# A change to a kernel

A Trainium2 kernel in raw Bass. Each change is traced through the code before it is run; then its result is given, and at the end why.

## The inputs

The reference program's inputs, by name, type and shape:

~~~text
x: float32 [6250, 96]
src: int32 [200000]
dst: int32 [200000]
edge_attr_32: float32 [200000, 32]
L0_gnn_W: float32 [96, 96]
L0_gnn_att_src: float32 [4, 24]
L0_gnn_att_dst: float32 [4, 24]
L0_gnn_gat_bias: float32 [96]
L0_gnn_proj_W: float32 [96, 96]
L0_gnn_proj_b: float32 [96]
L0_gnn_ln_g: float32 [96]
L0_gnn_ln_b: float32 [96]
L1_gnn_W1_msg: float32 [96, 96]
L1_gnn_W1_edge: float32 [32, 96]
L1_gnn_W1_root: float32 [96, 96]
L1_gnn_b1: float32 [96]
L1_gnn_W2_msg: float32 [96, 96]
L1_gnn_W2_edge: float32 [32, 96]
L1_gnn_W2_root: float32 [96, 96]
L1_gnn_b2: float32 [96]
L2_gnn_W1_l: float32 [96, 96]
L2_gnn_b1: float32 [96]
L2_gnn_W1_r: float32 [96, 96]
L2_gnn_W2_l: float32 [96, 96]
L2_gnn_b2: float32 [96]
L2_gnn_W2_r: float32 [96, 96]
L3_gnn_W1: float32 [96, 96]
L3_gnn_b1: float32 [96]
L3_gnn_W2: float32 [96, 96]
L3_gnn_b2: float32 [96]
L3_gnn_W3: float32 [96, 96]
L3_gnn_b3: float32 [96]
~~~

## The kernel

This version passes the check below. Parts that the changes do not touch are left out, as marked.

~~~python
from contextlib import ExitStack
import concourse.bass as bass
from concourse import mybir
P = 128
NODES = 6250
EDGES = 200000
DIM = 96
HEADS = 4
HDIM = DIM // HEADS
EDGE_DIM = 32
NB = -(-NODES // P)
NPAD = NB * P
LAST = NODES - (NB - 1) * P
GB = 7
NG = NB // GB
S = 8
T = -(-EDGES // (P * 2 * S)) * 2 * S
EPAD = P * T
ITERS = T // (2 * S)
SLOTS = 2 * ITERS
SAMPLES = 7
RUN = T // SAMPLES
assert RUN * SAMPLES == T
HW = HDIM + 1
SW = HEADS * HW
W0 = SW + HEADS
BIG = 1e30
OUT_COLS = 256
BF = 2 * P
GN = 8
GROUPS = NPAD // GN
BG = P // GN
TILES = EPAD // BF
STEPS = TILES + GROUPS
CS = 4
HALF = STEPS // 2
CW = GN * NB
BLOCK = BG * CW
TRASH = NB * P * BG
ROW_BYTES = 2 * CW
CH = 392
CHUNKS = STEPS // CH
TB_TILES = 7
assert HALF == CS * 2 * ITERS and CHUNKS * CH == STEPS and CW == CH
def tile_blocks(c):
    low, high = max(0, c * CH - GROUPS), min(TILES, (c + 1) * CH - 1)
    return range(low // P, high // P + 1)
# ... lines 48 to 52 left out
ALU = mybir.AluOpType
ACT = mybir.ActivationFunctionType
AX = mybir.AxisListType
ATT, PROJ, MAX1, MAX2, MEAN1, MEAN2, GCN1, GCN2, GCN3 = range(9)
PHASE_COLS = [W0 + HEADS, DIM] + [2 * DIM] * 4 + [DIM] * 3
PASS_OF_PHASE = {ATT: 0, MAX1: 1, MAX2: 2, MEAN1: 3, MEAN2: 4, GCN1: 5, GCN2: 6, GCN3: 7}
GATHER_PASSES = 3
MAX_PASSES = (1, 2)
EARLY, LATE = slice(0, NB - GB), slice(NB - GB, NB)
TABLE_ITERS = 13
RING = 4
LAPS = SLOTS // RING
assert LAPS * RING == SLOTS
K9 = S + 1
AD_FIRST = 14 * S
COLUMNS_SLOT = 12
PIECES_FROM = 4
SPLIT_BITS, SPLIT_MULT, SPLIT_SHIFT = 5, 2675, 17
assert all(((e >> SPLIT_BITS) * SPLIT_MULT) >> SPLIT_SHIFT == e // T for e in range(EPAD + 1))
def out_group_base(phase, kind):
    n = 0
    for f in range(9):
        if f == phase and kind == "rows":
            return n
        n += NG
        if PASS_OF_PHASE.get(f, GATHER_PASSES) < GATHER_PASSES:
            if f == phase:
                return n
            n += NG
def build(nc, x, src, dst, dst_before, src_tiles, dst_tiles, edge_attr, att_W, att_src, att_dst, gat_bias, proj_WT, proj_b, ln_g, ln_b,
# ... lines 83 to 85 left out
    def sb(name, shape, dt=F32):
        return ctx.enter_context(nc.sbuf_tensor(name, shape, dt))
    def sem(name):
        return ctx.enter_context(nc.semaphore(name))
    table0 = nc.dram_tensor("table0", (NPAD, W0), F32, kind="Internal").ap()
    table = nc.dram_tensor("table", (NPAD, DIM), F32, kind="Internal").ap()
    hist0 = nc.dram_tensor("hist0", (EPAD, W0), F32, kind="Internal").ap()
    hist = nc.dram_tensor("hist", (EPAD, DIM), F32, kind="Internal").ap()
    counts16 = nc.dram_tensor("counts16", ((NB + 1) * P * BG, CW), BF16, kind="Internal").ap()
    counts = nc.dram_tensor("counts", ((NB + 1) * P * BG, CW), F32, kind="Internal").ap()
    step_cols = nc.dram_tensor("step_cols", (P, 5, STEPS), F32, kind="Internal").ap()
    step_rows = nc.dram_tensor("step_rows", (1, STEPS), I32, kind="Internal").ap()
    ad_nodes = nc.dram_tensor("ad_nodes", (NPAD, HEADS), F32, kind="Internal").ap()
    ad_starts = nc.dram_tensor("ad_starts", (EPAD, HEADS), F32, kind="Internal").ap()
    last_row = nc.dram_tensor("last_row", (NPAD,), F32, kind="Internal").ap()
    start_row = nc.dram_tensor("start_row", (NPAD + 1,), F32, kind="Internal").ap()
    psX = ctx.enter_context(nc.psum_tensor("psX", [P, 1024], F32))
    psB = ctx.enter_context(nc.psum_tensor("psB", [P, 512], F32))
    weights = psB[:, 0:HEADS * K9].rearrange("p (h k) -> p h k", h=HEADS)
    X = sb("X", [P, NB, DIM])
    CG = sb("CG", [P, 4 * S * W0 + NB * DIM])
    C = CG[:, 4 * S * W0:].rearrange("p (b w) -> p b w", w=DIM)
    TB = sb("TB", [P, NB * W0])
    TB0 = TB[:, :].rearrange("p (b w) -> p b w", w=W0)
    TBW = TB[:, 0:NB * DIM].rearrange("p (b w) -> p b w", w=DIM)
    EG = sb("EG", [P, NB * W0])
    EG0 = EG[:, :].rearrange("p (b w) -> p b w", w=W0)
    EGW = EG[:, 0:NB * DIM].rearrange("p (b w) -> p b w", w=DIM)
    ARENA = sb("ARENA", [P, T * HEADS])
    AD = ARENA[:, :].rearrange("p (t h) -> p t h", h=HEADS)
    ROWB = ARENA[:, 0:NPAD]
    R = ARENA[:, 0:NB * DIM].rearrange("p (b w) -> p b w", w=DIM)
    CQ = ARENA[:, 0:NB * W0].rearrange("p (b w) -> p b w", w=W0)
    SEL16 = sb("SEL16", [P, NPAD], BF16)[:, :]
    SCR = sb("SCR", [P, 400])
    BUF = sb("BUF", [P, 6 * T])
    SRC = BUF[:, 0:T].bitcast(I32)
    reset, same = BUF[:, T:2 * T], BUF[:, 2 * T:3 * T]
    BEYOND = BUF[:, 2 * T:6 * T].bitcast(BF16).rearrange("p (s n) -> p s n", s=2)
    STAGE = BUF[:, 3 * T:3 * T + 2 * 5 * CH].rearrange("p (s a k) -> p s a k", s=2, a=5)
    EA = BUF[:, 2 * T:2 * T + 4 * P].rearrange("p (s a m) -> p s a m", s=2, a=2)
    ring0 = 2 * T + 4 * P
    RHS = BUF[:, ring0:ring0 + CS * CW].bitcast(BF16).rearrange("p (j a c) -> p j a c", j=CS, a=2)
    LO = BUF[:, ring0 + CS * CW:ring0 + CS * (CW + P)].bitcast(BF16).rearrange("p (j a c) -> p j a c", j=CS, a=2)
    ring1 = ring0 + CS * (CW + P)
    ACC = BUF[:, ring1:ring1 + CS * CW // 2].bitcast(BF16).rearrange("p (j c) -> p j c", j=CS)
    ring2 = ring1 + CS * CW // 2
    LOW = BUF[:, ring2:ring2 + 2 * CS * P].bitcast(BF16).rearrange("p (s j a c) -> p s j a c", s=2, j=CS, a=2)
    FAR = BUF[:, ring2 + 2 * CS * P:ring2 + 3 * CS * P].bitcast(BF16).rearrange("p (j a c) -> p j a c", j=CS, a=2)
    CNT16 = BUF[:, :].bitcast(BF16).rearrange("p (r c) -> p r c", r=3)
    CNT = BUF[:, 0:BLOCK]
    NOUGHT = BUF[:, BLOCK:BLOCK + 3 * DIM]
# ... lines 138 to 140 left out
    STEP = EG[:, 0:5 * HALF].rearrange("p (a k) -> p a k", a=5)
    ADDR = EG[0:1, 5 * HALF:6 * HALF].bitcast(I32)
    ROWS0 = CG[:, 0:RING * S * W0].rearrange("p (r k w) -> p r k w", r=RING, k=S)
    ROWSW = CG[:, 0:RING * S * DIM].rearrange("p (r k w) -> p r k w", r=RING, k=S)
    G = CG[:, 0:2 * S * W0].rearrange("p (s w) -> p s w", s=2)
    H = CG[:, 2 * S * W0:4 * S * W0].rearrange("p (s w) -> p s w", s=2)
    PARTS = CG[:, 0:NB * 3 * DIM // 2].bitcast(BF16).rearrange("p (b w) -> p b w", w=3 * DIM)
    MOST = SEL16[:, 0:BLOCK]
    Q_REST = SCR[:, 0:W0]
    Q_PARTS = SCR[:, W0:W0 + 3 * W0 // 2].bitcast(BF16).rearrange("p (a w) -> p a w", a=3)
# ... lines 151 to 155 left out
    terms = sb("terms", [P, 2, HEADS, K9])
    maxima = sb("maxima", [P, 1 + HEADS * K9])
    max9 = maxima[:, 1:].rearrange("p (h k) -> p h k", k=K9)
    EX = sb("EX", [P, 2, 2, HEADS, K9])
    reset_heads = sb("reset_heads", [P, 2, HEADS, K9])
    WR = sb("WR", [DIM + 1, 9, 2 * DIM])
    WE = sb("WE", [P, 2, 4, DIM])
# ... lines 163 to 166 left out
    XTQ = sb("XTQ", [P, 2 * GB * P])
    XT = XTQ[0:DIM + 1, 0:2 * GB * P].rearrange("k (j m) -> k j m", j=2)
    STG = sb("STG", [P, 2 * GB * DIM])
    state_cols = [STG[:, 0:SW * K9].rearrange("p (c k) -> p c k", k=K9), XTQ[:, 0:SW * K9].rearrange("p (c k) -> p c k", k=K9)]
# ... lines 171 to 213 left out
    ADN = sb("ADN", [P, NB, HEADS])
# ... lines 215 to 222 left out
    QT = XTQ[0:SW, 0:4 * P].rearrange("k (a m) -> k a m", a=4)
    Q = sb("Q", [P, W0])
    NODE_IOTA = ARENA[:, 0:NPAD].bitcast(I32)
    DST = C[:, :, :].rearrange("p b d -> p (b d)")[:, 0:T].bitcast(I32)
    PREV = C[:, :, :].rearrange("p b d -> p (b d)")[:, T:2 * T].bitcast(I32)
    RAW = EG[:, 0:2 * TB_TILES * BF].bitcast(I32).rearrange("p (a c) -> p a c", a=2)
    RAW_T = BUF[:, 3 * T:3 * T + TB_TILES * BF].bitcast(I32)
    GK = EG[:, 0:(STEPS + 2) // 2].bitcast(F16)
    ROW_I = EG[0:1, 800:800 + 2 * STEPS].bitcast(I32).rearrange("p (a k) -> p a k", a=2)
    ROW_F = EG[0:1, 800 + STEPS:800 + 2 * STEPS]
    ROW_KEPT = EG[0:1, 800 + 2 * STEPS:800 + 2 * STEPS + STEPS // 2].bitcast(F16)
    TILE_PARTS = C[:, :, :].rearrange("p b d -> p (b d)")[:, 0:4 * TB_TILES * BF // 2].bitcast(BF16).rearrange(
        "p (a b h m) -> p a b h m", a=4, b=TB_TILES, h=2)
    tk0 = 4 * TB_TILES * BF // 2
    TK = C[:, :, :].rearrange("p b d -> p (b d)")[:, tk0:tk0 + CH // 2].bitcast(F16)
    BEFORE = EG[:, 800:800 + GB * CH // 2].bitcast(BF16).rearrange("p (s k) -> p s k", s=GB)
    TILE_HOT = EG[:, 2200:2200 + TB_TILES * CH // 2].bitcast(BF16).rearrange("p (s k) -> p s k", s=TB_TILES)
    RUNS = EG[:, 0:2 * GB * RUN].bitcast(I32).rearrange("p (s j r) -> p s j r", s=2, j=GB)
    BELOW = EG[:, 2 * GB * RUN:3 * GB * RUN].rearrange("p (j r) -> p j r", j=GB)
    KEY = EG[0:NB, 3600:3600 + 2 * P].bitcast(I32).rearrange("p (a m) -> p a m", a=2)
    SHIFT = SEL16[:, 0:4 * P].bitcast(F32).rearrange("p (a m) -> p a m", a=2)
    psO = ctx.enter_context(nc.psum_tensor("psO", [P, 2048], F32))
    psA = ctx.enter_context(nc.psum_tensor("psA", [P, 512], F32))
    OUTG = psO[:, 0:GB * OUT_COLS].rearrange("p (j c) -> p j c", c=OUT_COLS)
    ETERM = psO[:, :].rearrange("p (s b c) -> p s b c", s=2, b=2)
    psM = [psA, psB, psX]
    SAME = psO[:, 0:T]
    step_sums = [psA[:, 0:CW], psB[:, 0:CW], psX[:, 512:512 + CW]]
    STEP_PS = psO[:, :].rearrange("p (a k) -> p a k", a=4)[:, :, 0:CH]
# ... lines 252 to 322 left out
    sums_ready = sem("sums_ready")
    sums_used = sem("sums_used")
    eterm_used = sem("eterm_used")
    scanned = sem("scanned")
    pass_begun = sem("pass_begun")
    resets_ready = sem("resets_ready")
    scales_made = sem("scales_made")
    scales_ready = sem("scales_ready")
    block_done = [sem(f"block_done{r}") for r in range(RING)]
    hist_stored = [sem(f"hist_stored{r}") for r in range(RING)]
    ea_loaded = [sem("ea_loaded0"), sem("ea_loaded1")]
    eterm_ready = [sem("eterm_ready0"), sem("eterm_ready1")]
    exp_in = sem("exp_in")
    exp_done = sem("exp_done")
    scales_known = sem("scales_known")
    normed = sem("normed")
# ... lines 339 to 342 left out
    turn = {e: sem(f"turn_{e}") for e in ("pe", "act", "dve", "pool", "sp")}
    dve_step = sem("dve_step")
    out_stored = sem("out_stored")
    block = ctx.enter_context(nc.Block())
# ... lines 347 to 365 left out
    ALL_LOADED = 16 * len(input_loads)
    edge_loads = [(DST, dst), (PREV, dst_before), (SRC[:, :], src)]
    EDGES_LOADED = 16 * len(edge_loads)
# ... lines 369 to 371 left out
    def load_blocks(eng, name, n, exact16):
        half = slice(0, BLOCK // 2) if name == "sp" else slice(BLOCK // 2, BLOCK)
        def load(i, j):
            B = n * NB + j
            room = CNT16[:, B % 3, half] if exact16 else CNT[:, half]
            source = blocks16 if exact16 else blocks32
            if n == 0:
                eng.wait_ge(block_seen, i * 3 + (j + 1))
                eng.sem_inc(turn[name], 1)
            eng.wait_ge(sums_ready, i * 3 + (B + 1 if exact16 else B + 3))
            eng.sem_inc(turn[name], 1)
            eng.dma_start(room, source[bass.ds(i * 3 + j, 1), :, half].rearrange("a p c -> (a p) c")
                          ).then_inc(block_loaded[B % 3], 16)
# ... lines 385 to 407 left out
        def gather_slot(u, tab, rows_in):
            for k in range(S):
                pool.indirect_dma_start(
                    out=rows_in[:, u % RING, k, :], out_offset=None, in_=tab,
                    in_offset=bass.IndirectOffsetOnAxis(ap=SRC[:, u * S + k:u * S + k + 1], axis=0)).then_inc(
                        gathered[u % RING], 16)
# ... lines 414 to 428 left out
        def second_and_third_parts(n):
            with pool.Fori(0, NG) as g:
                here = bass.ds(g * GB, GB)
                pool.wait_ge(rest_made, g + (n * NG + 1))
                pool.sem_inc(turn["pool"], 1)
                nc.gpsimd.tensor_copy(PARTS[:, here, DIM:2 * DIM], EGW[:, here, :]).then_inc(second_made, 1)
                pool.wait_ge(second_made, g + (n * NG + 1))
                pool.sem_inc(turn["pool"], 1)
                nc.gpsimd.tensor_tensor(PARTS[:, here, 2 * DIM:3 * DIM], EGW[:, here, :], PARTS[:, here, DIM:2 * DIM],
                                        ALU.subtract).then_inc(parts_made, 1)
        def gather_pass(q, tab, rows_in):
            for u in range(2 if q == 0 else 0, SLOTS):
                r, lap = u % RING, q * LAPS + u // RING
                if u >= RING:
                    pool.wait_ge(hist_stored[r], 16 * lap)
                gather_slot(u, tab, rows_in)
# ... lines 445 to 478 left out
        def store_table(q):
            tab = (table0 if q == 0 else table).rearrange("(b p) w -> p b w", p=P)
            tv = TB0 if q == 0 else TBW
            with sp.Fori(0, NG) as g:
                sp.wait_ge(table_made, g + (q * NG + 1))
                sp.dma_start(tab[:, bass.ds(g * GB, GB), :], tv[:, bass.ds(g * GB, GB), :]).then_inc(table_stored, 16)
# ... lines 485 to 503 left out
            def flush(u):
                _, starts_at = nc.values_load_multi_w_load_instructions(ADDR[0:1, u * CS:(u + 1) * CS], [mybir.EngineType.SP])
                for j in range(CS):
                    sp.wait_ge(acc_ready, m * HALF + u * CS + j + 3)
                    sp.dma_start(bass.AP(bytes16, starts_at[j], [[BG * ROW_BYTES, P], [1, ROW_BYTES]]),
                                 ACC[:, j, :].bitcast(U8)).then_inc(flushed[j], 16)
# ... lines 510 to 578 left out
    def _(pe):
# ... lines 580 to 585 left out
            def transpose_group(g):
                if f > 0:
                    pe.wait_ge(rows_ready, (f - 1) * NG + g + 1)
                    pe.wait_ge(xt_copied, f * NG + g)
                elif g:
                    pe.wait_ge(xt_copied, g)
                for k in range(GB):
                    mm = pe.transpose(psX[0:DIM, k * P:(k + 1) * P], rowsrc[:, g * GB + k, :], ident[:, :])
                mm.then_inc(transposed, 1)
            def multiply_group(g):
                pe.wait_ge(xt_copied, f * NG + g + 1)
                pe.wait_ge(out_used, g + (base + 1))
                for k in range(GB):
                    mm = pe.matmul(OUTG[:, k, 0:cols], XT[0:depth, g % 2, k * P:(k + 1) * P], WR[0:depth, f, 0:cols],
                                   start=True, stop=f != PROJ)
                    if f == PROJ:
                        mm = pe.matmul(OUTG[:, k, 0:cols], ident[:, :], X[:, g * GB + k, :], start=False, stop=True)
                mm.then_inc(out_ready, 1)
# ... lines 604 to 615 left out
        def edge_terms(q):
            m = MAX_PASSES.index(q)
            pe.wait_ge(out_used, out_group_base({1: MAX1, 2: MAX2}[q], "carry") + 1)
            for u in range(SLOTS):
# ... lines 620 to 625 left out
                for j in range(CS):
                    k = m * HALF + u * CS + j
                    sums = step_sums[k % 3]
                    if j == 0:
                        pe.wait_ge(low_ready, m * SLOTS + u + 1)
                    pe.wait_ge(onehot_ready, k + 1)
                    pe.matmul(sums, LOW[:, s, j, 0, :], RHS[:, j, 0, :], start=True, stop=False)
                    pe.matmul(sums, LOW[:, s, j, 1, :], RHS[:, j, 1, :], start=False, stop=True).then_inc(counted, 1)
            pe.wait_ge(acc_ready, (m + 1) * HALF + 2)
        def sum_by_counts(n, exact16):
            def sum_block(i, j, first):
                B = n * NB + j
# ... lines 638 to 680 left out
            def wait_small():
                small[0] += 1
                pe.wait_ge(small_ready, small[0])
# ... lines 684 to 729 left out
        def add_sample(j, last):
            for b in range(NB):
                mm = pe.matmul(psA[:, b:b + 1], BEYOND[:, j, b * P:(b + 1) * P], ones_b[:, 0:1], start=False, stop=last,
                               skip_group_check=True)
            mm.then_inc(beyond_added, 1)
# ... lines 735 to 784 left out
    def _(act):
        def rows_transposed(f, g):
            act.wait_ge(transposed, f * NG + g + 1)
            if g >= 2:
                act.wait_ge(out_ready, out_group_base(f, "rows") + g - 1)
            if f == PROJ:
                nc.scalar.activation(XT[0:DIM, g % 2, :], psX[0:DIM, 0:GB * P], ACT.Identity,
                                     bias=gbT[:, 0:1]).then_inc(xt_copied, 1)
            else:
                nc.scalar.copy(XT[0:DIM, g % 2, :], psX[0:DIM, 0:GB * P]).then_inc(xt_copied, 1)
        def root_rows(f, g):
            act.wait_ge(table_made, PASS_OF_PHASE[f] * NG + g + 1)
            nc.scalar.copy(R[:, g * GB:(g + 1) * GB, :], OUTG[:, :, DIM:2 * DIM]).then_inc(out_used, 1)
        def node_phase(f, first=0):
            for g in range(first, NG):
                rows_transposed(f, g)
                if g and f in (MAX1, MAX2, MEAN1, MEAN2):
                    root_rows(f, g - 1)
            if f in (MAX1, MAX2, MEAN1, MEAN2):
                root_rows(f, NG - 1)
        def attention_pass():
            stored_rows = hist0.rearrange("(p t) w -> p t w", p=P)
            def head_resets(u):
                nc.scalar.copy(reset_heads[:, u % 2, :, 1:K9],
                               reset[:, u * S:(u + 1) * S].unsqueeze(1).broadcast_to([P, HEADS, S])).then_inc(resets_ready, 1)
            def rows_back(u):
                nc.scalar.copy(ROWS0[:, u % RING, :, 0:SW],
                               state_cols[u % 2][:, :, 1:K9].rearrange("p c k -> p k c")).then_inc(block_done[u % RING], 1)
            def store(u):
                act.wait_ge(block_done[u % RING], u // RING + 1)
                act.dma_start(stored_rows[:, u * S:(u + 1) * S, :], ROWS0[:, u % RING, :, :]).then_inc(hist_stored[u % RING], 16)
            act.wait_ge(out_ready, NG)
            act.wait_ge(pass_begun, 1)
            head_resets(0)
            head_resets(1)
            for u in range(SLOTS):
                if u:
                    act.wait_ge(scanned, u)
                act.wait_ge(exp_in, u + 1)
                nc.scalar.activation(EX[:, u % 2, 0, :, :], EX[:, u % 2, 0, :, :], ACT.Exp).then_inc(scales_made, 1)
                nc.scalar.activation(weights, EX[:, u % 2, 1, :, :], ACT.Exp).then_inc(exp_done, 1)
                if u + 2 < SLOTS:
                    head_resets(u + 2)
                act.wait_ge(scales_made, u + 1)
                nc.scalar.copy(scales[:, :, 1:K9].rearrange("p (h w) k -> p h w k", w=HW),
                               EX[:, u % 2, 0, :, 1:K9].unsqueeze(2).broadcast_to([P, HEADS, HW, S])).then_inc(scales_ready, 1)
                if u:
                    rows_back(u - 1)
                    store(u - 1)
                piece = u - PIECES_FROM
                c = (piece - 2 - COLUMNS_SLOT) // 3
                if (piece - 2 - COLUMNS_SLOT) % 3 == 0 and c in range(CHUNKS):
                    act.wait_ge(stage_ready, c + 1)
                    act.dma_start(step_cols[:, :, c * CH:(c + 1) * CH], STAGE[:, c % 2, :, :]
                                  ).then_inc(stage_stored[c % 2], 16)
                if piece == 2 * TABLE_ITERS + 1:
                    act.wait_ge(step_row_ready, 1)
                    act.dma_start(step_rows, ROW_I[:, 0, :]).then_inc(step_row_stored, 16)
            act.wait_ge(scanned, SLOTS)
            rows_back(SLOTS - 1)
            store(SLOTS - 1)
        def running_pass(f, q):
            stored_rows = hist.rearrange("(p t) w -> p t w", p=P)
            def column_resets(u):
                nc.scalar.copy(reset_cols[:, :, 1:K9],
                               reset[:, u * S:(u + 1) * S].unsqueeze(1).broadcast_to([P, DIM // 2, S])).then_inc(resets_ready, 1)
            def rows_back(u):
                nc.scalar.copy(ROWSW[:, u % RING, :, :],
                               max_cols[u % 2][:, :, 1:K9].rearrange("p c k -> p k c")).then_inc(block_done[u % RING], 1)
            def store(u):
                act.wait_ge(block_done[u % RING], q * LAPS + u // RING + 1)
                act.dma_start(stored_rows[:, u * S:(u + 1) * S, :], ROWSW[:, u % RING, :, :]).then_inc(hist_stored[u % RING], 16)
# ... lines 857 to 860 left out
            def low_one_hots(u):
                if u >= 2:
                    act.wait_ge(counted, m * HALF + (u - 1) * CS + 1)
                if u or m:
                    act.wait_ge(low_ready, m * SLOTS + u)
                for j in range(CS):
                    for a in range(2):
                        far = nc.scalar.activation(FAR[:, j, a, :], iota16[:, 0:P], ACT.Square,
                                                   bias=STEP[:, 2 + a, u * CS + j:u * CS + j + 1], scale=-1.0)
                far.then_inc(low_far, 1)
                act.wait_ge(low_far, m * SLOTS + u + 1)
                nc.scalar.activation(LOW[:, u % 2, :, :, :], FAR, ACT.Relu, bias=ones[:, 0:1], scale=-1.0).then_inc(low_ready, 1)
            low_one_hots(0)
            for u in range(SLOTS):
                if u:
                    act.wait_ge(scanned, q * SLOTS + u)
                column_resets(u)
                if u:
                    rows_back(u - 1)
                    store(u - 1)
                if u + 1 < SLOTS:
                    low_one_hots(u + 1)
            act.wait_ge(scanned, (q + 1) * SLOTS)
            rows_back(SLOTS - 1)
            store(SLOTS - 1)
        exps = [2 * ITERS]
        def exp(ap):
            exps[0] += 1
            act.wait_ge(exp_in, exps[0])
            nc.scalar.activation(ap, ap, ACT.Exp).then_inc(exp_done, 1)
        roots = [0]
        def root(ap):
            roots[0] += 1
            act.wait_ge(sqrt_in, roots[0])
            nc.scalar.activation(ap, ap, ACT.Sqrt).then_inc(sqrt_done, 1)
        def deviations(blocks):
            roots[0] += 1
            act.wait_ge(sqrt_in, roots[0])
            nc.scalar.activation(stat[:, 1, blocks], stat[:, 1, blocks], ACT.Sqrt, bias=eps[:, 0:1],
                                 scale=1.0 / DIM).then_inc(sqrt_done, 1)
        def normalise(V, g, done):
            for b in range(g * GB, (g + 1) * GB):
                last = nc.scalar.activation(V[:, b, :], V[:, b, :], ACT.Identity, bias=stat[:, 0, b:b + 1], scale=stat[:, 1, b:b + 1])
            last.then_inc(done, 1)
        def norm_of_sums(f):
            deviations(EARLY)
            act.wait_ge(scales_known, roots[0] - 1)
            for g in range(NG - 1):
                normalise(X, g, rows_ready)
            if f == MEAN2:
                rows_transposed(GCN1, 0)
            deviations(LATE)
            act.wait_ge(scales_known, roots[0] - 1)
            normalise(X, NG - 1, rows_ready)
# ... lines 915 to 917 left out
        root(dis[:, :])
        nc.scalar.copy(SAME, same).then_inc(same_copied, 1)
        attention_pass()
        exp(QT[:, 1, :])
        exp(QT[:, 3, :])
        def projected_rows(g):
            act.wait_ge(out_ready, out_group_base(PROJ, "rows") + g + 1)
            nc.scalar.copy(C[:, g * GB:(g + 1) * GB, :], OUTG[:, :, 0:DIM]).then_inc(out_used, 1)
        def exp_of_group(g):
            exp(E3[:, :, g * GB:(g + 1) * GB, :])
# ... lines 928 to 981 left out
    def _(dve):
        steps = [0, 0]
        def link(ins, behind=0):
            steps[0] += 1
            ins.then_inc(dve_step, 1)
            dve.wait_ge(dve_step, steps[1] + (steps[0] - behind))
        def per(v, n, w):
            return v.unsqueeze(2).broadcast_to([P, n, w])
        def row(j, n):
            return rows[:, j:j + 1, :].broadcast_to([P, n, DIM])
        tt = nc.vector.tensor_tensor
        ts = nc.vector.tensor_scalar
        stt = nc.vector.scalar_tensor_tensor
# ... lines 995 to 1046 left out
        def split(here, g):
            rest = EGW[:, here, :]
            link(nc.vector.tensor_copy(PARTS[:, here, 0:DIM], TBW[:, here, :]))
            link(tt(rest, TBW[:, here, :], PARTS[:, here, 0:DIM], ALU.subtract))
            dve.sem_inc(rest_made, 1)
        def halves_of(V, b):
            return nc.vector.bn_stats(halves[:, b, :], V[:, b, :])
        def squares(blocks):
            link(tt(mean_m2[:, blocks, :], halves[:, blocks, 1:3], halves[:, blocks, 4:6], ALU.add))
            link(tt(stat[:, 0, blocks], halves[:, blocks, 1], halves[:, blocks, 4], ALU.subtract))
            link(tt(stat[:, 0, blocks], stat[:, 0, blocks], stat[:, 0, blocks], ALU.mult))
            link(stt(stat[:, 1, blocks], stat[:, 0, blocks], DIM / 4.0, mean_m2[:, blocks, 1], ALU.mult, ALU.add))
            dve.sem_inc(sqrt_in, 1)
        def scales_of(blocks):
            roots[0] += 1
            dve.wait_ge(sqrt_done, roots[0])
            link(nc.vector.reciprocal(stat[:, 1, blocks], stat[:, 1, blocks]))
            link(stt(stat[:, 0, blocks], mean_m2[:, blocks, 0], -0.5, stat[:, 1, blocks], ALU.mult, ALU.mult))
            dve.sem_inc(scales_known, 1)
# ... lines 1066 to 1080 left out
        def node_rows(f):
            for g in range(NG):
                take_rows(f, g)
            rows_taken(f)
        def rows_taken(f):
            if f in PASS_OF_PHASE:
                dve.wait_ge(table_made, (PASS_OF_PHASE[f] + 1) * NG)
            dve.wait_ge(out_used, out_group_base(f, "rows") + NG + 1)
        def bias_row():
            link(nc.vector.memset(XTQ[DIM:DIM + 1, :], 1.0))
# ... lines 1091 to 1104 left out
        def ad_along_rest(h):
            link(nc.vector.tensor_tensor_scan(out=AD[:, AD_FIRST:T, h], data0=SAME[:, AD_FIRST:T], data1=AD[:, AD_FIRST:T, h],
                                              initial=AD[:, AD_FIRST - 1, h:h + 1], op0=ALU.mult, op1=ALU.add))
        def group_ends():
            link(nc.vector.memset(tile_ends[:, :, :], 8000.0))
            dve.wait_ge(ends8_loaded, 16)
            link(nc.vector.tensor_copy(ends8_i[known, 0, :], ends8[known, :]))
            link(ts(ends8_i[known, 0, :], ends8_i[known, 0, :], 8, None, ALU.logical_shift_right))
            link(tt(ends8_i[known, 0, :], ends8_i[known, 0, :], ends8_i[known, 1, :], ALU.add))
            for c in range(CHUNKS):
                link(ts(tile_ends[known, c, :], ends8_i[known, 0, :], -float(c * CH), None, ALU.add))
        def tile_codes():
            dve.wait_ge(tiles_loaded, 32)
            link(ts(RAW_T, RAW[:, 0, :], 7, None, ALU.logical_shift_right))
            link(stt(RAW[:, 1, :], RAW[:, 1, :], float(NB), RAW_T, ALU.mult, ALU.add))
        def tile_part(a):
            raw, bits = ((1, 0xFF), (1, 0xFF00), (1, 0xFF0000), (0, P - 1))[a]
            link(ts(RAW_T, RAW[:, raw, :], bits, None, ALU.bitwise_and))
            link(nc.vector.tensor_copy(TILE_PARTS[:, a, :, :, :].rearrange("p b h m -> p (b h m)"), RAW_T))
        def group_of_steps(c):
            return GK[:, 1 + c * CH:1 + (c + 1) * CH]
        def groups_before(c):
            if c == 0:
                link(nc.vector.memset(GK[:, 0:1], -1.0))
                link(nc.vector.memset(GK[:, STEPS + 1:STEPS + 2], -1.0))
            for col in range(GB):
                ts(BEFORE[:, col, :], iota16[:, :], tile_ends[:, c, col:col + 1], None, ALU.is_ge).then_inc(before_ready, 1)
        hots = [0]
        def pick_tiles(c):
            dve.wait_ge(before_used, GB * (c + 1))
            link(nc.vector.tensor_copy(group_of_steps(c), psA[:, 0:CH]))
            link(stt(TK, iota16[:, :], float(c * CH), group_of_steps(c), ALU.add, ALU.subtract))
            for n, b in enumerate(tile_blocks(c)):
                ts(TILE_HOT[:, n, :], TK, node_f[:, b:b + 1], None, ALU.is_equal).then_inc(hot_ready, 1)
                hots[0] += 1
        def take_columns(c):
            group = group_of_steps(c)
            dve.wait_ge(hot_used, hots[0])
            if c >= 2:
                dve.wait_ge(stage_stored[c % 2], 16)
            for h in range(2):
                stt(STAGE[:, c % 2, h, :], group, -float(CW), STEP_PS[:, h, :], ALU.mult, ALU.add).then_inc(cols_taken, 1)
                nc.vector.tensor_copy(STAGE[:, c % 2, 2 + h, :], STEP_PS[:, 2 + h, :]).then_inc(cols_taken, 1)
            dve.wait_ge(cols_taken, 4 * (c + 1))
            link(tt(STAGE[:, c % 2, 4, :], group, GK[:, c * CH:(c + 1) * CH], ALU.is_equal))
            dve.sem_inc(stage_ready, 1)
# ... lines 1151 to 1163 left out
        def last_rows():
            row = ROW_I[:, 0, :]
            link(tt(ROW_F, ROW_F, ROW_KEPT, ALU.mult))
            link(tt(row, row, ROW_F, ALU.add))
            link(ts(row, row, float(ROW_BYTES), None, ALU.mult))
            dve.sem_inc(step_row_ready, 1)
        def table_piece(u):
            if u < HEADS:
                ad_along_rest(u)
            elif u == 4:
                group_ends()
            elif u == 5:
                tile_codes()
            elif u < 10:
                tile_part(u - 6)
            elif u < COLUMNS_SLOT - 2 + 3 * CHUNKS:
                (groups_before, pick_tiles, take_columns)[(u - 10) % 3]((u - 10) // 3)
            elif u < 24:
                group_rows(u - 22)
            elif u == 24:
                last_rows()
        def add_offset(g):
            here = slice(g * GB, (g + 1) * GB)
            link(tt(X[:, here, :], X[:, here, :], row(LB, GB), ALU.add))
        link(stt(startN, run_f[:, :], float(RUN), inner[:, :], ALU.mult, ALU.add))
        dve.sem_inc(small_ready, 1)
        dve.wait_ge(small_done, 1)
# ... lines 1191 to 1194 left out
        link(ts(valid[:, :], degN[:, :], 1.0, None, ALU.min))
        link(stt(nf[:, :], valid[:, :], -float(2 * EPAD), startN, ALU.mult, ALU.add))
        link(ts(nf[:, :], nf[:, :], float(2 * EPAD), None, ALU.add))
        link(nc.vector.tensor_copy(dst0[:, :], DST[:, 0:1]))
        nc.vector.tensor_copy(start_i[:, :], nf[:, :]).then_inc(node_idx, 1)
        dve.wait_ge(ends_back, 16)
        link(ts(lastf[:, :], ends[:, :], -1.0, 0.0, ALU.add, ALU.max))
        link(nc.vector.tensor_copy(KEY[:, 0, :], starts[:, :]))
        link(nc.vector.tensor_copy(KEY[:, 1, :], lastf[:, :]))
# ... lines 1204 to 1206 left out
        link(tt(ends[:, :], KEY[:, 0, :], KEY[:, 1, :], ALU.is_lt))
        link(stt(lastf[:, :], KEY[:, 1, :], float(T), ends[:, :], ALU.mult, ALU.mult))
        dve.sem_inc(rows_out, 1)
        dve.wait_ge(node_idx, 1)
        link(ts(nf[:, :], endN[:, :], -1.0, 0.0, ALU.add, ALU.max))
        link(nc.vector.tensor_copy(last_i[:, :], nf[:, :]))
        link(tt(same[:, :], DST, PREV, ALU.is_equal))
# ... lines 1214 to 1216 left out
        link(nc.vector.memset(same[:, 0:1], 0.0))
        link(ts(reset[:, :], same[:, :], -1.0, BIG, ALU.add, ALU.mult))
        dve.wait_ge(rowb_loaded, 16)
        link(ts(SEL16, ROWB, bound[:, 0:1], None, ALU.is_equal))
        dve.sem_inc(rowb_used, 1)
        link(ts(vpen[:, :], valid[:, :], -1.0, BIG, ALU.add, ALU.mult))
        link(ts(rcnt[:, :], degN[:, :], 1.0, None, ALU.max))
        link(nc.vector.reciprocal(rcnt[:, :], rcnt[:, :]))
        link(ts(dis[:, :], degN[:, :], 1.0, None, ALU.add))
# ... lines 1226 to 1236 left out
        def small_sent():
            small[0] += 1
            dve.sem_inc(small_ready, 1)
        def small_got():
            small[1] += 1
            dve.wait_ge(small_done, small[1])
        dve.wait_ge(same_copied, 1)
        dve.wait_ge(ad_first, 16)
        for h in range(HEADS):
            link(nc.vector.tensor_tensor_scan(out=AD[:, 0:AD_FIRST, h], data0=SAME[:, 0:AD_FIRST], data1=AD[:, 0:AD_FIRST, h],
                                              initial=0.0, op0=ALU.mult, op1=ALU.add))
        def step(ins):
            steps[0] += 1
            ins.then_inc(dve_step, 1)
        def attention_pass():
            def logits(u):
                r, b = u % RING, u % 2
                here = slice(u * S, (u + 1) * S)
                z = terms[:, 1, :, 1:K9]
                dve.wait_ge(gathered[r], 16 * S * (u // RING + 1))
                link(tt(z.rearrange("p h k -> p k h"), ROWS0[:, r, :, SW:W0], AD[:, here, :], ALU.add))
                step(stt(z, z, 0.2, z, ALU.mult, ALU.max))
                dve.wait_ge(resets_ready, u + 1)
                dve.wait_ge(dve_step, steps[0])
                link(nc.vector.tensor_tensor_scan(
                    out=maxima[:, 1:], data0=reset_heads[:, b, :, :].rearrange("p h k -> p (h k)"),
                    data1=terms[:, 1, :, :].rearrange("p h k -> p (h k)"), initial=0.0, op0=ALU.add, op1=ALU.max))
                link(tt(terms[:, 0, :, :].rearrange("p h k -> p (h k)"), maxima[:, 0:HEADS * K9],
                        reset_heads[:, b, :, :].rearrange("p h k -> p (h k)"), ALU.add))
                tt(EX[:, b, :, :, :].rearrange("p a h k -> p a (h k)"), terms[:, :, :, :].rearrange("p a h k -> p a (h k)"),
                   maxima[:, 1:].unsqueeze(1).broadcast_to([P, 2, HEADS * K9]), ALU.subtract).then_inc(exp_in, 1)
                step(nc.vector.tensor_copy(ROWS0[:, r, :, SW:W0], max9[:, :, 1:K9].rearrange("p h k -> p k h")))
                dve.wait_ge(exp_in, u + 1)
                step(nc.vector.tensor_copy(terms[:, 1, :, 0:1], max9[:, :, S:K9]))
            def states(u):
                r, b = u % RING, u % 2
                if u >= 2:
                    dve.wait_ge(block_done[(u - 2) % RING], (u - 2) // RING + 1)
                dve.wait_ge(exp_done, u + 1)
                step(tt(state_cols[b][:, :, 1:K9].rearrange("p (h w) k -> p h w k", w=HW),
                        ROWS0[:, r, :, 0:SW].rearrange("p k (h w) -> p h w k", w=HW),
                        weights[:, :, 1:K9].unsqueeze(2).broadcast_to([P, HEADS, HW, S]), ALU.mult))
                if u:
                    dve.wait_ge(scanned, u)
                step(nc.vector.tensor_copy(state_cols[b][:, :, 0:1], state_cols[1 - b][:, :, S:K9]))
                dve.wait_ge(scales_ready, u + 1)
                dve.wait_ge(dve_step, steps[0])
                nc.vector.tensor_tensor_scan(out=state_flat[b], data0=scales_flat, data1=state_flat[b], initial=0.0,
                                             op0=ALU.mult, op1=ALU.add).then_inc(scanned, 1)
            link(nc.vector.memset(scales[:, :, 0:1], 0.0))
            link(nc.vector.memset(state_cols[1][:, :, S:K9], 0.0))
            dve.sem_inc(pass_begun, 1)
            logits(0)
            for u in range(SLOTS):
                if u + 1 < SLOTS:
                    logits(u + 1)
                states(u)
                piece = u - PIECES_FROM
                if 0 <= piece < 2 * TABLE_ITERS:
                    table_piece(piece)
                elif 0 <= piece < 2 * TABLE_ITERS + NG:
                    add_offset(piece - 2 * TABLE_ITERS)
        def running_pass(q):
# ... lines 1300 to 1309 left out
            def one_hots(n):
                j, k = n % CS, m * HALF + n - 2
                if n >= 2:
                    dve.wait_ge(acc_ready, k + 2)
                ts(RHS[:, j, 0, :], iota16[:, :], STEP[:, 0, n:n + 1], None, ALU.is_equal)
                if n >= 2:
                    dve.wait_ge(counted, k + 2)
                ts(RHS[:, j, 1, :], iota16[:, :], STEP[:, 1, n:n + 1], None, ALU.is_equal).then_inc(onehot_ready, 1)
            def accumulate(n):
                j, k = n % CS, m * HALF + n
                dve.wait_ge(flushed[j], 16 * (k // CS + 1))
                stt(ACC[:, j, :], ACC[:, (j - 1) % CS, :], STEP[:, 4, n:n + 1], step_sums[k % 3], ALU.mult, ALU.add).then_inc(acc_ready, 1)
            for u in range(SLOTS):
                i, s = u // 2, u % 2
                r, b = u % RING, u % 2
                for j in range(CS):
# ... lines 1326 to 1328 left out
                    if j == 0:
                        if u:
                            dve.wait_ge(scanned, q * SLOTS + u)
                        step(nc.vector.tensor_copy(max_cols[b][:, :, 0:1], max_cols[1 - b][:, :, S:K9]))
                if u >= 2:
                    dve.wait_ge(block_done[(u - 2) % RING], q * LAPS + (u - 2) // RING + 1)
                dve.wait_ge(dve_step, steps[0])
                dve.wait_ge(resets_ready, q * SLOTS + u + 1)
                dve.wait_ge(eterm_ready[s], m * ITERS + i + 1)
                dve.wait_ge(gathered[r], 16 * S * (q * LAPS + u // RING + 1))
                tt(max_cols[b][:, :, 1:K9].rearrange("p c (a k) -> p c a k", a=2),
                   ROWSW[:, r, :, :].rearrange("p (a k) c -> p c a k", a=2),
                   ETERM[:, s, :, 0:4 * DIM].rearrange("p a (k c) -> p c a k", c=DIM), ALU.add).then_inc(eterm_used, 1)
                dve.wait_ge(eterm_used, m * SLOTS + u + 1)
                half = DIM // 2 * K9
                for c in range(2):
                    columns = max_flat[b][:, c * half:(c + 1) * half]
                    scan = nc.vector.tensor_tensor_scan(out=columns, data0=reset_flat, data1=columns, initial=0.0,
                                                        op0=ALU.add, op1=ALU.max)
                scan.then_inc(scanned, 1)
            for n in range(HALF - 2, HALF):
                dve.wait_ge(acc_ready, m * HALF + n + 2)
                dve.wait_ge(counted, m * HALF + n + 2)
                accumulate(n)
            dve.wait_ge(scanned, (q + 1) * SLOTS)
            dve.wait_ge(block_done[RING - 1], (q + 1) * LAPS)
            dve.wait_ge(counted, (m + 1) * HALF + 1)
            dve.sem_inc(end_free, 1)
        def split_carries(w):
            link(nc.vector.tensor_copy(Q_PARTS[:, 0, 0:w], Q[:, 0:w]))
            link(tt(Q_REST[:, 0:w], Q[:, 0:w], Q_PARTS[:, 0, 0:w], ALU.subtract))
            link(nc.vector.tensor_copy(Q_PARTS[:, 1, 0:w], Q_REST[:, 0:w]))
            link(tt(Q_PARTS[:, 2, 0:w], Q_REST[:, 0:w], Q_PARTS[:, 1, 0:w], ALU.subtract))
        def carries(f, q):
            base = out_group_base(f, "carry")
            if q == 0:
                dve.wait_ge(scanned, SLOTS)
                link(nc.vector.tensor_copy(F0[:, 0:SW].unsqueeze(2), state_cols[1][:, :, S:K9]))
                link(nc.vector.tensor_copy(F0[:, W0:W0 + SW].rearrange("p (h w) -> p h w", w=HW),
                                           max9[:, :, S:K9].broadcast_to([P, HEADS, HW])))
                dve.wait_ge(block_done[RING - 1], LAPS)
                small_sent()
                small_got()
                link(nc.vector.tensor_tensor_scan(out=QT[:, 0, :], data0=wneg[0:SW, :], data1=psA[0:SW, P:2 * P],
                                                  initial=0.0, op0=ALU.add, op1=ALU.max))
                link(nc.vector.tensor_copy(QT[:, 1, 0:1], wneg[0:SW, 0:1]))
                link(tt(QT[:, 1, 1:P], QT[:, 0, 0:P - 1], wneg[0:SW, 1:P], ALU.add))
                link(tt(QT[:, 1, 1:P], QT[:, 1, 1:P], QT[:, 0, 1:P], ALU.subtract))
                link(tt(QT[:, 3, :], psA[0:SW, P:2 * P], QT[:, 0, :], ALU.subtract))
                dve.sem_inc(exp_in, 2)
                dve.wait_ge(exp_done, 2 * ITERS + 2)
                link(tt(QT[:, 3, :], QT[:, 3, :], psA[0:SW, 0:P], ALU.mult))
                link(nc.vector.tensor_tensor_scan(out=QT[:, 2, :], data0=QT[:, 1, :], data1=QT[:, 3, :],
                                                  initial=0.0, op0=ALU.mult, op1=ALU.add))
                small_sent()
                small_got()
# ... lines 1385 to 1388 left out
            else:
                small_sent()
                small_got()
                link(nc.vector.tensor_tensor_scan(out=QT[0:DIM, 0, :], data0=wneg[0:DIM, :], data1=psA[0:DIM, 0:P],
                                                  initial=0.0, op0=ALU.add, op1=ALU.max))
                small_sent()
                small_got()
                link(nc.vector.tensor_copy(Q[:, 0:DIM], psB[:, 0:DIM]))
                split_carries(DIM)
                small_sent()
            start = steps[0]
            with dve.Fori(0, NG) as g:
                steps[1] = g
# ... lines 1402 to 1412 left out
        def finish_maxima(f, q, g):
# ... lines 1414 to 1422 left out
            else:
                link(stt(part, part, 0.01, part, ALU.mult, ALU.max))
                link(tt(X[:, here, :], X[:, here, :], part, ALU.add))
                for b in range(g * GB, (g + 1) * GB):
                    step(halves_of(X, b))
                dve.wait_ge(dve_step, steps[0])
                squares(here)
                scales_of(here)
        def finish_block(f, here):
            part = EGW[:, here, :]
            if f in (MEAN1, MEAN2):
                link(stt(part, part, rcnt[:, here], R[:, here, :], ALU.mult, ALU.add))
            else:
                link(tt(part, part, TBW[:, here, :], ALU.add))
                link(stt(part, part, dis[:, here], row({GCN1: B_G1, GCN2: B_G2, GCN3: B_G3}[f], 1), ALU.mult, ALU.add))
            if f in (MEAN1, GCN1, GCN2):
                link(ts(part, part, 0.0, None, ALU.max))
            else:
                link(tt(X[:, here, :], X[:, here, :], part, ALU.add))
                link(halves_of(X, here.start))
        def sum_of_parts(ps, into):
            return nc.vector.reduce_sum(into, ps[:, 0:3 * DIM].rearrange("p (a w) -> p w a", w=DIM), AX.X)
        def sum_by_counts(f, n):
            def see_block(j):
                B = n * NB + j
                dve.wait_ge(block_loaded[B % 3], 32 * (B // 3 + 1))
                dve.wait_ge(block_seen, j + 3)
                tt(MOST, MOST, CNT16[:, B % 3, :], ALU.max).then_inc(block_seen, 1)
            def take_block(j):
                B = n * NB + j
# ... lines 1453 to 1477 left out
            if n == 0:
# ... lines 1479 to 1485 left out
                with dve.If(flag == 1):
                    nc.vector.memset(ACC32, 0.0).then_inc(again_step, 1)
                    dve.wait_ge(again_step, 1)
                    for m in range(2):
                        dve.wait_ge(again_steps_loaded, 32 * (m + 1))
                        with dve.Fori(0, HALF) as k:
# ... lines 1492 to 1498 left out
                            dve.sem_inc(turn["dve"], 1)
                            stt(ACC32, ACC32, STEP[:, 4, column], psA[:, 0:CW], ALU.mult, ALU.add).then_inc(again_acc, 1)
                    dve.wait_ge(again_acc, STEPS)
                    dve.sem_inc(again_step, AGAIN_LINKS - 1)
# ... lines 1503 to 1514 left out
        AGAIN_LINKS = 3
        def again(ins, count):
            ins.then_inc(again_step, 1)
            dve.wait_ge(again_step, count)
            dve.sem_inc(turn["dve"], 1)
# ... lines 1520 to 1523 left out
        def projected_halves(g):
            dve.wait_ge(out_used, out_group_base(PROJ, "rows") + g + 2)
            for b in range(g * GB, (g + 1) * GB):
                step(halves_of(C, b))
# ... lines 1528 to 1532 left out
        for g in range(NG):
# ... lines 1534 to 1541 left out
            dve.sem_inc(exp_in, 1)
            dve.wait_ge(exp_done, 2 * ITERS + 3 + g)
            for j, V in enumerate((EG0, CQ, TB0)):
                Vh = V[:, here, 0:SW].rearrange("p b (h w) -> p b h w", w=HW)
# ... lines 1546 to 1555 left out
        projected_halves(NG - 1)
        dve.wait_ge(dve_step, steps[0])
        squares(slice(0, NB))
        scales_of(slice(0, NB))
        for g in range(NG):
# ... lines 1561 to 1564 left out
            for b in range(g * GB, (g + 1) * GB):
                step(halves_of(X, b))
            dve.wait_ge(dve_step, steps[0])
            squares(here)
            if g >= 3:
# ... lines 1570 to 1595 left out
_INS = ["x", "src", "dst", "dst_before", "src_tiles", "dst_tiles", "edge_attr", "L0_gnn_W", "L0_gnn_att_src", "L0_gnn_att_dst",
# ... lines 1597 to 1601 left out
def kernel(**inputs):
# ... lines 1603 to 1625 left out
    for name in _INS:
        a = _np.ascontiguousarray(laid[name])
        arrays[f"in_{name}"] = a
        args.append(nc.dram_tensor(f"in_{name}", a.shape, _mybir.dt.from_np(a.dtype), kind="ExternalInput").ap())
    args.append(nc.dram_tensor("out_0", (NODES, DIM), F32, kind="ExternalOutput").ap())
# ... lines 1631 to 1634 left out
~~~

## The check

Each version is built for the chip and then run in the instruction-level simulator with its race detector on. The run must end, and the outputs must be finite and agree with the reference within bounds. A version can fail by a data race, a semaphore race, a deadlock, NaN or inf, wrong values, a read of memory that it has not written, or a refusal by the build. The simulator fills memory that was never written with NaN and refuses most reads of bytes that still belong to an earlier tile.

## Change 1, to the kernel above

~~~diff
--- before.py
+++ after.py
@@ -326,7 +326,6 @@
     scanned = sem("scanned")
     pass_begun = sem("pass_begun")
     resets_ready = sem("resets_ready")
-    scales_made = sem("scales_made")
     scales_ready = sem("scales_ready")
     block_done = [sem(f"block_done{r}") for r in range(RING)]
     hist_stored = [sem(f"hist_stored{r}") for r in range(RING)]
@@ -805,8 +804,8 @@
         def attention_pass():
             stored_rows = hist0.rearrange("(p t) w -> p t w", p=P)
             def head_resets(u):
-                nc.scalar.copy(reset_heads[:, u % 2, :, 1:K9],
-                               reset[:, u * S:(u + 1) * S].unsqueeze(1).broadcast_to([P, HEADS, S])).then_inc(resets_ready, 1)
+                return nc.scalar.copy(reset_heads[:, u % 2, :, 1:K9],
+                                      reset[:, u * S:(u + 1) * S].unsqueeze(1).broadcast_to([P, HEADS, S]))
             def rows_back(u):
                 nc.scalar.copy(ROWS0[:, u % RING, :, 0:SW],
                                state_cols[u % 2][:, :, 1:K9].rearrange("p c k -> p k c")).then_inc(block_done[u % RING], 1)
@@ -816,16 +815,16 @@
             act.wait_ge(out_ready, NG)
             act.wait_ge(pass_begun, 1)
             head_resets(0)
-            head_resets(1)
+            head_resets(1).then_inc(resets_ready, 1)
             for u in range(SLOTS):
                 if u:
                     act.wait_ge(scanned, u)
                 act.wait_ge(exp_in, u + 1)
-                nc.scalar.activation(EX[:, u % 2, 0, :, :], EX[:, u % 2, 0, :, :], ACT.Exp).then_inc(scales_made, 1)
+                nc.scalar.activation(EX[:, u % 2, 0, :, :], EX[:, u % 2, 0, :, :], ACT.Exp)
                 nc.scalar.activation(weights, EX[:, u % 2, 1, :, :], ACT.Exp).then_inc(exp_done, 1)
                 if u + 2 < SLOTS:
                     head_resets(u + 2)
-                act.wait_ge(scales_made, u + 1)
+                act.wait_ge(exp_done, u + 1)
                 nc.scalar.copy(scales[:, :, 1:K9].rearrange("p (h w) k -> p h w k", w=HW),
                                EX[:, u % 2, 0, :, 1:K9].unsqueeze(2).broadcast_to([P, HEADS, HW, S])).then_inc(scales_ready, 1)
                 if u:
@@ -1249,26 +1248,35 @@
             steps[0] += 1
             ins.then_inc(dve_step, 1)
         def attention_pass():
+            z = terms[:, 1, :, 1:K9]
+            scale_terms = terms[:, 0, :, :].rearrange("p h k -> p (h k)")
+            row_terms = terms[:, 1, :, :].rearrange("p h k -> p (h k)")
+            def resets_of(u):
+                return reset_heads[:, u % 2, :, :].rearrange("p h k -> p (h k)")
             def logits(u):
-                r, b = u % RING, u % 2
-                here = slice(u * S, (u + 1) * S)
-                z = terms[:, 1, :, 1:K9]
+                r = u % RING
                 dve.wait_ge(gathered[r], 16 * S * (u // RING + 1))
-                link(tt(z.rearrange("p h k -> p k h"), ROWS0[:, r, :, SW:W0], AD[:, here, :], ALU.add))
-                step(stt(z, z, 0.2, z, ALU.mult, ALU.max))
-                dve.wait_ge(resets_ready, u + 1)
+                return tt(z.rearrange("p h k -> p k h"), ROWS0[:, r, :, SW:W0], AD[:, u * S:(u + 1) * S, :], ALU.add)
+            def leaky():
+                return stt(z, z, 0.2, z, ALU.mult, ALU.max)
+            def running_maxima(u):
+                return nc.vector.tensor_tensor_scan(out=maxima[:, 1:], data0=resets_of(u), data1=row_terms, initial=0.0,
+                                                    op0=ALU.add, op1=ALU.max)
+            def exponents(u):
+                tt(scale_terms, maxima[:, 0:HEADS * K9], resets_of(u), ALU.add)
+                step(nc.vector.tensor_copy(ROWS0[:, u % RING, :, SW:W0], max9[:, :, 1:K9].rearrange("p h k -> p k h")))
                 dve.wait_ge(dve_step, steps[0])
-                link(nc.vector.tensor_tensor_scan(
-                    out=maxima[:, 1:], data0=reset_heads[:, b, :, :].rearrange("p h k -> p (h k)"),
-                    data1=terms[:, 1, :, :].rearrange("p h k -> p (h k)"), initial=0.0, op0=ALU.add, op1=ALU.max))
-                link(tt(terms[:, 0, :, :].rearrange("p h k -> p (h k)"), maxima[:, 0:HEADS * K9],
-                        reset_heads[:, b, :, :].rearrange("p h k -> p (h k)"), ALU.add))
-                tt(EX[:, b, :, :, :].rearrange("p a h k -> p a (h k)"), terms[:, :, :, :].rearrange("p a h k -> p a (h k)"),
+                tt(EX[:, u % 2, :, :, :].rearrange("p a h k -> p a (h k)"), terms[:, :, :, :].rearrange("p a h k -> p a (h k)"),
                    maxima[:, 1:].unsqueeze(1).broadcast_to([P, 2, HEADS * K9]), ALU.subtract).then_inc(exp_in, 1)
-                step(nc.vector.tensor_copy(ROWS0[:, r, :, SW:W0], max9[:, :, 1:K9].rearrange("p h k -> p k h")))
+            def carry_maxima(u):
                 dve.wait_ge(exp_in, u + 1)
-                step(nc.vector.tensor_copy(terms[:, 1, :, 0:1], max9[:, :, S:K9]))
-            def states(u):
+                return nc.vector.tensor_copy(terms[:, 1, :, 0:1], max9[:, :, S:K9])
+            def carry_state(u):
+                b = u % 2
+                if u:
+                    dve.wait_ge(scanned, u)
+                step(nc.vector.tensor_copy(state_cols[b][:, :, 0:1], state_cols[1 - b][:, :, S:K9]))
+            def product(u):
                 r, b = u % RING, u % 2
                 if u >= 2:
                     dve.wait_ge(block_done[(u - 2) % RING], (u - 2) // RING + 1)
@@ -1276,21 +1284,38 @@
                 step(tt(state_cols[b][:, :, 1:K9].rearrange("p (h w) k -> p h w k", w=HW),
                         ROWS0[:, r, :, 0:SW].rearrange("p k (h w) -> p h w k", w=HW),
                         weights[:, :, 1:K9].unsqueeze(2).broadcast_to([P, HEADS, HW, S]), ALU.mult))
-                if u:
-                    dve.wait_ge(scanned, u)
-                step(nc.vector.tensor_copy(state_cols[b][:, :, 0:1], state_cols[1 - b][:, :, S:K9]))
+            def states(u):
+                b = u % 2
                 dve.wait_ge(scales_ready, u + 1)
-                dve.wait_ge(dve_step, steps[0])
                 nc.vector.tensor_tensor_scan(out=state_flat[b], data0=scales_flat, data1=state_flat[b], initial=0.0,
                                              op0=ALU.mult, op1=ALU.add).then_inc(scanned, 1)
+            def slot(u):
+                after = u + 1 < SLOTS
+                if after:
+                    carry_maxima(u)
+                    logits(u + 1)
+                carry_state(u)
+                if after:
+                    dve.wait_ge(dve_step, steps[0])
+                    leaky()
+                product(u)
+                dve.wait_ge(dve_step, steps[0])
+                if after:
+                    running_maxima(u + 1)
+                states(u)
+                if after:
+                    dve.wait_ge(scanned, u + 1)
+                    exponents(u + 1)
             link(nc.vector.memset(scales[:, :, 0:1], 0.0))
             link(nc.vector.memset(state_cols[1][:, :, S:K9], 0.0))
             dve.sem_inc(pass_begun, 1)
-            logits(0)
+            link(logits(0))
+            link(leaky())
+            dve.wait_ge(resets_ready, 1)
+            link(running_maxima(0))
+            exponents(0)
             for u in range(SLOTS):
-                if u + 1 < SLOTS:
-                    logits(u + 1)
-                states(u)
+                slot(u)
                 piece = u - PIECES_FROM
                 if 0 <= piece < 2 * TABLE_ITERS:
                     table_piece(piece)
~~~

### Trace

1. The hunks in order.
 - Semaphore list: `scales_made` goes.
 - ACT `head_resets`: returns its copy, which no longer increments `resets_ready`. It touches `reset_heads` and `reset`.
 - ACT slot loop: only `head_resets(1)` increments `resets_ready`. The first Exp on `EX[:, u % 2, 0]` has no increment, and the scales copy waits on `exp_done` instead of `scales_made`.
 - DVE `logits`: cut into `logits`, `leaky`, `running_maxima`, `exponents` and `carry_maxima`. These touch `terms`, `maxima`, `reset_heads`, `EX` and `ROWS0`.
 - DVE `states`: cut into `carry_state`, `product` and `states`, touching `state_cols`, `weights` (psB) and `scales`.
 - A new `slot(u)` interleaves them, and the prologue does block 0 with links.

2. Constants: T = ceil(200000/2048)·16 = 98·16 = 1568, so ITERS = 98, SLOTS = 196 and LAPS = 49.

3. Removal of `scales_made`. The scales copy reads `EX[:, u % 2, 0]`, written by the first Exp. ACT then runs the `weights` Exp with `.then_inc(exp_done, 1)`, and `act.wait_ge(exp_done, u + 1)` comes before the copy. The Trainium skill gives ScalarE a strict FIFO queue, and the increment belongs to the later of the two activations. At u=0 the wait is 1, at u=100 it is 101, at u=195 it is 196. One increment per slot is unchanged, so the later `2 * ITERS + 2` still counts correctly. Closed by that wait.

4. Does `running_maxima(u + 1)` read `reset_heads[(u+1)%2]` before ACT fills it, now that the wait per slot is gone? Block 0 is covered by `dve.wait_ge(resets_ready, 1)`, whose increment sits on `head_resets(1)`, issued after `head_resets(0)`. That covers block 1 too. For slot u=1, block 2 is filled by `head_resets(2)` in ACT trip 0, before the copy that raises `scales_ready` to 1, and DVE passed `dve.wait_ge(scales_ready, 1)` in `states(0)`. For u=100, block 101 is filled in ACT trip 99, before `scales_ready` reaches 100, which `states(99)` awaited. The last is block 195, filled in trip 193. The data is ordered.

5. The opposite direction: `head_resets(u + 2)` overwrites `reset_heads[u%2]` after `act.wait_ge(exp_in, u + 1)`. Its readers are `running_maxima(u)` and the `scale_terms` add. Both precede the `EX` subtraction that increments `exp_in`, and the `dve_step` wait in `exponents` lies between. Closed.

6. DVE chain of slot 0.
 - `carry_maxima(0)` waits `exp_in` 1, so the `EX` subtraction no longer reads `terms`.
 - It writes column 0 while `logits(1)` writes columns 1:9, which are disjoint.
 - `carry_state(0)` steps, and `dve.wait_ge(dve_step, steps[0])` follows before `leaky()`. That step is the latest instruction on a FIFO engine, so both earlier writes are done.
 - `product(0)` steps and is awaited, which also covers `leaky`.
 - `running_maxima(1)` then reads settled `terms`.
 - `states(0)` increments `scanned`, and `dve.wait_ge(scanned, 1)` covers the maxima scan issued before it.
 - `exponents(1)` adds into `scale_terms`, copies maxima to `ROWS0[:, 1, :, SW:W0]` with a step, waits, then subtracts.
 No read-after-write is left bare.

7. `maxima` is overwritten by `running_maxima(u+1)`. Earlier readers are the `scale_terms` add and the `ROWS0` copy (both covered by the wait in `exponents(u)`), the `EX` subtraction (`exp_in` u+1) and `carry_maxima(u)` (before the awaited step). At u=195 `after` is false, so `max9` keeps block 195 for `carries`. Block 195 has b=1, and `state_cols[1]` is what `carries` reads. Closed.

8. `carry_state(u)` now runs before the `block_done` wait. ACT `rows_back(u-2)` may still be reading `state_cols[b][:, :, 1:K9]`, but the write is column 0 only and its source is column S of the other buffer, settled by `scanned` ≥ u. Element-wise these are disjoint. The product, which writes 1:K9, keeps `dve.wait_ge(block_done[(u - 2) % RING], ...)`.

9. `weights` lies in psB. ACT writes it for u+1 only after `scanned` ≥ u+1, and `product(u)` was awaited before that scan. `EX[(u+1)%2]` was last read by the scales copy of trip u-1, awaited through `scales_ready`. No collision appears. The moved maxima copy into `ROWS0` ends before `exp_in`, which ACT awaits before storing the block.

10. Can the attention slots stall? DVE slot u needs `exp_done` u+1, which needs `exp_in` u+1 (made in slot u-1, or by the prologue) and `scanned` u. ACT's `scales_ready` u+1 needs nothing later. `block_done` for u-2 is raised in ACT trip u-1. All 196 slots can finish.

11. Now the other users of `resets_ready`. In the passing code attention raised it once per block: `head_resets(0)`, `head_resets(1)`, then u+2 for u = 0..193, for 196 in all. In the changed code only `head_resets(1).then_inc(resets_ready, 1)` counts, and attention ends with 1.

12. The DVE `running_pass` is untouched: `dve.wait_ge(resets_ready, q * SLOTS + u + 1)`. `MAX_PASSES = (1, 2)`, so q=1 and u=0 ask for 197. ACT's `column_resets(u)` adds one per trip. At u=0 it takes the count from 1 to 2. The next `column_resets(1)` stands behind `act.wait_ge(scanned, q * SLOTS + u)`, which is 197. Attention left `scanned` at 196, and the 197th increment is on the DVE scan that follows the wait for 197 resets.

13. Could q be relative in that pass, or another line make up 195? The same function waits `scanned` ≥ `q * SLOTS + u` and `block_done` on `q * LAPS`, both counting attention's share, so q is absolute. Parts of `running_pass` are left out, but the diff alters none of them, and the printed increments matched 197 exactly before the change. The count is now 2 against 197. ACT waits for `scanned` 197 and DVE waits for `resets_ready` 197: a cycle.

14. Weighing. The new interleaving in attention is ordered throughout, its riskiest read being `reset_heads`, closed by `scales_ready`. The certain fault comes later, at the first slot of the first max pass. The dropped increments leave `resets_ready` 195 short, so DVE and ACT wait on each other on every schedule. The forecast is a hang.

Verdict before the run: it deadlocks (chance of passing: 3 in 100).

### Result

The version deadlocked.

~~~text
DeadlockException: Deadlock detected!
simulate(): machine quiescent with 31 timeline(s) still parked — deadlock:
  core 0 I-15847: parked on SemWait { wait: SyncWait { sync_type: semaphore, id: 159, ant_name: Some("acc_ready"), wait_mode: sem_ge_imm, wait_value: Some(5), wait_reg: None }, receive_overhead_ns: 0 }
  core 0 I-24871: parked on SemWait { wait: SyncWait { sync_type: semaphore, id: 157, ant_name: Some("onehot_ready"), wait_mode: sem_ge_imm, wait_value: Some(5), wait_reg: None }, receive_overhead_ns: 29 }
  core 0 I-38052: parked on SemWait { wait: SyncWait { sync_type: semaphore, id: 184, ant_name: Some("scanned"), wait_mode: sem_ge_imm, wait_value: Some(197), wait_reg: None }, receive_overhead_ns: 8 }
[cut]
~~~

## Trying a fix

Steps 11 to 13 found this. `scanned` 197 is ACT's wait before `column_resets(1)`; PE's `onehot_ready` 5 opens slot 1, and `acc_ready` 5 fits `flush(0)`, j=2. DVE's wait on `resets_ready` falls in the cut part. Its target must count attention's single increment.

~~~diff
--- before.py
+++ after.py
@@ -1359,5 +1359,5 @@
                     dve.wait_ge(block_done[(u - 2) % RING], q * LAPS + (u - 2) // RING + 1)
                 dve.wait_ge(dve_step, steps[0])
-                dve.wait_ge(resets_ready, q * SLOTS + u + 1)
+                dve.wait_ge(resets_ready, m * SLOTS + u + 2)
                 dve.wait_ge(eterm_ready[s], m * ITERS + i + 1)
                 dve.wait_ge(gathered[r], 16 * S * (q * LAPS + u // RING + 1))
~~~

Attention leaves 1, and `column_resets(u)` of max pass m brings the count to exactly `m * SLOTS + u + 2`: 2 first, 393 at the end. The wait stays exact, and `m` is already used in that function. The risk is a left-out user of `resets_ready`. The printed orderings in attention hold, so a pass is likely. Chance of passing: 88 in 100.

The patched version passed the check.

The pass confirms that the patch cures the fault: attention and both max passes run to the end with values within bounds. The simulator bears this out; the patched version was not run on a chip. The new target adds no order and gives up no part of the change. Restoring the increment in `head_resets` would be another place to mend. That the DVE wait is among the parked ones is inferred from the code.

## Why change 1 failed

The rule comes from the code: a cumulative wait must count the increments really made by then, and it can never pass if its target lies above what the semaphore can reach while it is held. Before the change, `head_resets` raised `resets_ready` once per block, so attention's share was the `q * SLOTS` that the first max pass assumed, and the next `column_resets` met its wait. A chip would hang as well: the semaphore can never reach the value, and the Trainium skill's page on debugging hangs lists an unsatisfiable set of semaphore waits as a cause.

The trace in hindsight. The trace's verdict was right. Steps 11 and 12 decided it, and both hold. Step 13 inferred that q is absolute, with parts of `running_pass` left out; the parked wait on `scanned` for 197 agrees with that, and the pass after only the DVE target was lowered bears it out. The patched version keeps the new attention interleaving and changes one later wait, so its pass in the simulator agrees with the closures in steps 3 to 10.

To carry over. When a change merges or drops increments on a semaphore that counts across passes, recount every later wait on it, including those in functions the diff leaves untouched.
